# A change to a kernel

A Trainium2 kernel in raw Bass for eight cores. Each change is traced through the code before it is run; then its result is given, and at the end why.

## The inputs

From the reference program:

~~~python
kernel_name = 'mk_vit_tower_d2_tok_img256_r4_ace20c'
~~~

The reference program's inputs, by name, type and shape, before any split over the cores:

~~~text
x: float32 [16, 64, 128, 64]
L0_tok_W: float32 [64, 1152]
L0_attn_w_qkv: float32 [64, 192]
L0_attn_b_qkv: float32 [192]
L0_attn_w_proj: float32 [64, 64]
L0_attn_b_proj: float32 [64]
L0_ffn_gate_w: float32 [64, 16]
L0_ffn_gate_b: float32 [16]
L0_ffn_w1: float32 [16, 64, 128]
L0_ffn_b1: float32 [16, 128]
L0_ffn_w2: float32 [16, 128, 64]
L0_ffn_b2: float32 [16, 64]
L0_ffn_gamma: float32 [64]
L0_ffn_beta: float32 [64]
L1_attn_w_qkv: float32 [192, 64]
L1_attn_w_proj: float32 [64, 64]
L1_attn_b_proj: float32 [64]
L1_ffn_W_fx: float32 [64, 512]
L1_ffn_b_fx: float32 [512]
L1_ffn_W_x: float32 [64, 512]
L1_ffn_b_x: float32 [512]
L1_ffn_W_slice: float32 [64, 64]
L1_ffn_b_slice: float32 [64]
L1_ffn_W_q: float32 [64, 64]
L1_ffn_W_k: float32 [64, 64]
L1_ffn_W_v: float32 [64, 64]
L1_ffn_W_out: float32 [512, 64]
L1_ffn_b_out: float32 [64]
L1_ffn_temperature: float32 [1, 8, 1, 1]
~~~

## The kernel

This version passes the check below. Parts that the changes do not touch are left out, as marked.

~~~python
from contextlib import ExitStack
import numpy as np
import concourse.bass as bass
from concourse import mybir
ALU = mybir.AluOpType
ACT = mybir.ActivationFunctionType
AX = mybir.AxisListType
F32 = mybir.dt.float32
BF16 = mybir.dt.bfloat16
BF = np.dtype("bfloat16")
EPS = 1e-5
CORES = 8
NB = 2
P = 128
C = 64
T = 1024
# ... lines 17 to 21 left out
class Misc:
    def __init__(self, bank):
        self.bank, self.free = bank, None
    def take(self, pe):
        if self.free is not None:
            pe.wait_ge(*self.free)
def wide(v):
    return v.unsqueeze(2).broadcast_to([P, v.shape[1], C])
def dve_centre(dve, x, xc, xsq, sums, squares, sem, at, stages=range(5)):
    for stage in stages:
        if stage:
            dve.wait_ge(sem, at + stage)
# ... lines 34 to 46 left out
class Norm:
    def __init__(self, nc, ctx):
        def sb(n, shape, dt=F32):
            return ctx.enter_context(nc.sbuf_tensor(f"norm_{n}", shape, dt))
        def sem(n):
            return ctx.enter_context(nc.semaphore(f"norm_{n}"))
# ... lines 53 to 55 left out
        self.rest = sb("rest", [P, NT, C])
# ... lines 57 to 86 left out
    def act_x1(self, act, n, k):
# ... lines 88 to 91 left out
        act.activation(self.x12[:, :, 0, :], xn, ACT.Copy).then_inc(self.x1_done, 1)
        act.activation(self.x13[:, :, 0, :], xn, ACT.Copy).then_inc(self.x1_done, 1)
    def pool_split(self, pool, n, k):
        xn = self.split_source(n, k)
        pool.wait_ge(self.x1_done, 2 * k + 2)
        pool.tensor_tensor(self.x12[:, :, 1, :], xn, self.x12[:, :, 0, :], ALU.subtract).then_inc(self.split_done, 1)
        pool.tensor_tensor(self.rest[:], xn, self.x12[:, :, 0, :], ALU.subtract).then_inc(self.split_done, 1)
# ... lines 99 to 110 left out
    def act_keep(self, act, n, k, misc, which):
        xt = (self.xt12, self.xt13)[which][n % 2]
# ... lines 113 to 115 left out
def split3(eng, src, parts, rest, sem, at):
    eng.tensor_copy(parts[0], src).then_inc(sem, 1)
    eng.wait_ge(sem, at + 1)
    eng.tensor_tensor(rest, src, parts[0], ALU.subtract).then_inc(sem, 1)
    eng.wait_ge(sem, at + 2)
    eng.tensor_copy(parts[1], rest).then_inc(sem, 1)
    eng.wait_ge(sem, at + 3)
    eng.tensor_tensor(rest, rest, parts[1], ALU.subtract).then_inc(sem, 1)
    eng.wait_ge(sem, at + 4)
    eng.tensor_copy(parts[2], rest).then_inc(sem, 1)
    eng.wait_ge(sem, at + 5)
# ... lines 127 to 130 left out
def embed_phase(nc, ctx, mem, banks, norm, H, io):
    xs, ab, w18, dft, mw, ii = mem["xs"], mem["ab"], mem["w18"], mem["dft"], mem["mw"], mem["ii"]
    fold = banks[:, 6, :].rearrange("p (o k) -> p o k", o=C)
    halves = banks[:, 0:2, :].rearrange("p h (n v) -> p h n v", n=8)
    idle = banks[:, 5, :]
    both = banks[:, 2:4, :].rearrange("p h (b a c) -> p h b a c", b=NB, a=4)
    def sem(n):
        return ctx.enter_context(nc.semaphore(f"tok_{n}"))
# ... lines 139 to 141 left out
    def sync(sp):
        def step(what, b, arg):
            if what == "load":
                if b == 0:
                    sp.dma_start(w18[:], io["w18"]).then_inc(s_const, 16)
                    sp.dma_start(dft[:], io["dft"]).then_inc(s_const, 16)
                    sp.dma_start(ii[:], io["ii"]).then_inc(s_const, 16)
                for nh, rows in enumerate((slice(0, 9), slice(9, 17))):
                    sp.dma_start(xs[b][:, rows], io["x"][b][:, rows]).then_inc(x_loaded[b][nh], 16)
        return step
    def tensor(pe):
        def keep_warm(n):
            zeros = norm.x12[:].rearrange("p t k c -> p (t k c)")
# ... lines 155 to 217 left out
class AttentionPlan:
    GH = 4
    QT = 4
    def __init__(self, heads, hd, causal, early, parts, lead, fetched, begin, free):
        self.heads, self.hd, self.causal = heads, hd, causal
# ... lines 223 to 226 left out
        self.at = [(k, kt) for k, (_, _, qh) in enumerate(self.units) for kt in range(4 * qh + 4 if causal else NT)]
# ... lines 228 to 232 left out
        self.before = [sum(len(m) for m in self.maxima[:k]) for k in range(len(self.units) + 1)]
# ... lines 234 to 243 left out
    def spread(self, todo, lead, fetched, begin):
# ... lines 245 to 250 left out
        for g in range(len(self.at)):
# ... lines 252 to 258 left out
            while n < len(todo) and owed >= load[n] / 2 and g >= needs[n]:
                owed -= load[n]
                here.append(todo[n])
                n += 1
            owed = min(owed, 0.0) if n < len(todo) and g < needs[n] else owed
            found.append(here)
        return found
    def width(self, g):
        k, kt = self.at[g]
# ... lines 268 to 270 left out
    def last(self, g):
        return g + 1 == len(self.at) or self.at[g + 1][0] != self.at[g][0]
# ... lines 273 to 275 left out
    def ended(self, g):
        return [k for k, last in self.found_by.items() if last == g]
def attention_phase(nc, ctx, mem, banks, misc, norm, H, name, plan, item, io, h_ready, earlier, banks_free):
    heads, hd, causal = plan.heads, plan.hd, plan.causal
    GH, R, PACK, QT, U, STEPS = plan.GH, plan.R, plan.PACK, plan.QT, plan.U, plan.STEPS
    units, maxima, width = plan.units, plan.maxima, plan.width
    SCALE = float(hd) ** -0.5
    PROBS = mem["probs"].shape[1] // GH
    SCORES = 3
    scores_t = banks[:, 0:SCORES, :]
# ... lines 286 to 291 stand in the diff
    xn, xt, qk32, rest, parts = mem["xn"], mem["xt"], mem["qk32"], mem["rest"], mem["parts"]
    yy, yt, ot, rden = mem["yy"], mem["yt"], mem["ot"], mem["rden"]
    mxp, mneg, mrest, mparts_all, mrows = mem["mxp"], mem["mneg"], mem["mrest"], mem["mparts"], mem["mrows"]
    mparts = mparts_all[:].rearrange("p (a k j q) -> p a k j q", a=PACK, k=3, j=GH // PACK)
    ident, identb, mask = mem["ident"], mem["identb"], mem["mask"]
    def sb(n, shape, dt=F32):
        return ctx.enter_context(nc.sbuf_tensor(f"{name}_{n}", shape, dt))
    def sem(n):
        return ctx.enter_context(nc.semaphore(f"{name}_{n}"))
    wqk = sb("wqk", [P, 2, P])
    wv = sb("wv", [P, P])
    wp = sb("wp", [P, P])
# ... lines 304 to 315 stand in the diff
    mrow_ready, mrow_kept, mrow_loaded = sem("mrow_ready"), sem("mrow_kept"), sem("mrow_loaded")
    st_ready, exp_done, pv_done, ot_kept = sem("st_ready"), sem("exp_done"), sem("pv_done"), sem("ot_kept")
    o_ready, den_done, y_done = sem("o_ready"), sem("den_done"), sem("y_done")
    yt_ready, yt_kept, proj_ready, h_done = sem("yt_ready"), sem("yt_kept"), sem("proj_ready"), sem("h_done")
    loads = [(wqk, "wqk"), (wv, "wv"), (wp, "wp"), (bqk, "bqk"), (bv, "bv"), (bp, "bp")]
    if item == 0:
        loads += [(ident, "ident"), (identb, "identb"), (mask, "mask")]
    NCONST = 16 * len(loads)
# ... lines 324 to 330 stand in the diff
            for a in range(PACK):
                q_rows = stack[b, half, 0].rearrange("r (t a) x -> a r t x", a=PACK)[a]
                k_rows = stack[b, half, 1].rearrange("r (t a) x -> a r t x", a=PACK)[a]
                sp.dma_start(qs[b][64 * a:64 * a + R, half], q_rows).then_inc(stack_read[b][half], 16)
                sp.dma_start(ks[b][64 * a:64 * a + R, half, 0:heads].rearrange("p (t a) x -> p t a x", a=PACK)[:, :, a],
                             k_rows).then_inc(stack_read[b][half], 16)
        def send_rows(k):
            b, h0, qh = units[k]
            sp.wait_ge(mrow_kept, k + 1)
            for a in range(PACK):
                r0, t0, n = 64 * a + 6 * hd, h0 // PACK, GH // PACK
                sp.dma_start(qs[b][r0:r0 + 3, qh, t0:t0 + n], mrows[3 * QT * n * a:3 * QT * n * (a + 1), :])\
                  .then_inc(mrow_loaded, 16)
        def step(what, b, arg):
# ... lines 345 to 350 stand in the diff
                                     io["mfill"][side].rearrange("r h (f x) -> f (r h) x", f=2)).then_inc(s_fill, 16)
            elif what == "stack":
                for side in range(1 if POOL_STORES and b == 0 else 2):
                    store(sp, b, arg, side, stack_written[arg])
            elif what == "fetch":
                fetch(b, arg)
            elif what == "rows":
                send_rows(arg)
            elif what == "do":
                for k in plan.ended(b * STEPS + arg - 2):
                    send_rows(k)
            elif what == "end":
                sp.wait_ge(mrow_loaded, 16 * PACK * U * NB)
        return step
    POOL_STORES = item == 0
# ... lines 366 to 372 stand in the diff
            groups = (src[:, 0:3], src[:, 0:2], src[:, 0:1])
# ... lines 374 to 389 stand in the diff
                norm.pool_ln(pool, item + b, arg[0])
            elif what == "stack" and POOL_STORES and b == 0:
                store(pool, b, arg, 1, keys_written[arg])
            elif what == "parts" and arg[1] == "pool":
                split_qk(pool, b, arg[0])
            elif what == "consts":
                if PACK == 2:
                    for i in range(2):
                        pool.memset(qs[i][:].bitcast(F32), 0.0).then_inc(s_zero, 1)
                        pool.memset(ks[i][:].bitcast(F32), 0.0).then_inc(s_zero, 1)
        return step
    def scalar(act_e):
        def maxima_rows(k):
            act_e.wait_ge(mrow_ready, k + 1)
            if k:
                act_e.wait_ge(mrow_loaded, 16 * PACK * k)
            act_e.activation(mrows[:], short[:].bitcast(BF16)[0:GH * 3 * QT, 0:P], ACT.Copy).then_inc(mrow_kept, 1)
        def keep_out(g):
            k = plan.at[g][0]
            act_e.wait_ge(pv_done, g + 1)
            if k:
                act_e.wait_ge(o_ready, k)
            act_e.activation(ot[:], out_t, ACT.Copy).then_inc(ot_kept, 1)
        def exponentials(g):
            w, slot = width(g)[1], g % PROBS
            if g >= PROBS:
                act_e.wait_ge(pv_done, g + 1 - PROBS)
            for j in range(GH):
                n = GH * g + j
                act_e.wait_ge(st_ready, n + 1)
                act_e.activation(probs[:, GH * slot + j, 0:w], scores_t[:, n % SCORES, 0:w], ACT.Exp,
                                 scale=SCALE).then_inc(exp_done, 1)
        def step(what, b, arg):
            if what == "xt":
                act_e.wait_ge(xt_ready, 2 * b + arg + 1)
                src = way(b, arg).bank[:, 0:2 * P].rearrange("p (a c) -> p a c", a=2)
# ... lines 426 to 432 stand in the diff
                act_e.wait_ge(qk_ready, 2 * b + arg + 1)
                src = way(b, arg).bank[:].rearrange("p (e a c) -> p a e c", e=2, a=2)
                half = slice(512 * arg, 512 * arg + 512)
                dst = qk32[:, half].rearrange("p (a e c) -> p a e c", a=2, e=2)
# ... lines 437 to 442 stand in the diff
                g = b * STEPS + arg
                exponentials(g)
                for k in plan.ended(g - 2):
                    maxima_rows(k)
                if g and plan.last(g - 1):
                    keep_out(g - 1)
            elif what == "finish":
                keep_out(NB * STEPS - 1)
            elif what == "yt":
                act_e.wait_ge(yt_ready, b + 1)
                act_e.activation(yt[:], short[:].rearrange("p (a c) -> p a c", a=4), ACT.Copy).then_inc(yt_kept, 1)
        return step
    def tensor(pe):
        K = P if PACK == 2 else R
        fetched = []
        def maximum(k, m):
            b, h0, qh = units[k]
            qt, kh, j, w = maxima[k][m]
            n = plan.before[k] + m
            out, before = banks[:, plan.bank[n], :], plan.bank_before[n]
            if before is not None:
                pe.wait_ge(max_done, before + 1)
# ... lines 465 to 471 stand in the diff
                          ks[b][0:K, kh, hh, 0:w], start=True, stop=not diag)
            if diag:
                r = pe.matmul(out[:, w - P:w], identb[:], mask[:, 0, :], start=False, stop=True)
            r.then_inc(max_ready, 1)
        def maxima_rows(k):
            pe.wait_ge(mpath, 5 * k + 5)
            misc.take(pe)
            pe.transpose(short[:].bitcast(BF16)[0:GH * 3 * QT, 0:P], mparts_all[:], identb[:]).then_inc(mrow_ready, 1)
            misc.free = (mrow_kept, k + 1)
        def products(g):
            k, kt = plan.at[g]
            b, h0, qh = units[k]
            q0, w, _ = width(g)
            pe.wait_ge(exp_done, GH * g + GH)
            if g == 0:
                pe.wait_ge(max_done, plan.early)
# ... lines 488 to 490 left out
            for j in range(GH):
                r = pe.matmul(out_t[32 * j:32 * j + 32, q0 - 512 * qh:512], vv[b][:, kt, h0 + j, :],
                              probs[:, GH * slot + j, 0:w], start=(kt == 0), stop=plan.last(g),
                              skip_group_check=True)
            r.then_inc(pv_done, 1)
        def score(g, j):
            k, kt = plan.at[g]
            b, h0, qh = units[k]
            q0, w, diag = width(g)
            n = GH * g + j
# ... lines 501 to 503 left out
            r = pe.matmul(into, ks[b][0:K, kt // 4, h0 + j, P * (kt % 4):P * (kt % 4) + P],
                          qs[b][0:K, qh, (h0 + j) // PACK, q0 - 512 * qh:512], start=True, stop=not diag)
# ... lines 506 to 508 left out
        def find(g, part):
            for granule in plan.granules(g, part, 4):
                maximum(*granule)
        def step(what, b, arg):
            if what == "xt":
                if b == 0:
                    pe.wait_ge(s_const, NCONST)
                pe.wait_ge(norm.xn_done, 2 * (item + b) + arg + 1)
                way(b, arg).take(pe)
                for a in range(2):
                    t = 4 * arg + 2 * a
                    r = pe.transpose(way(b, arg).bank[:, P * a:P * a + P],
                                     xn[:, t:t + 2, :].rearrange("p a c -> p (a c)"), ident[:])
                r.then_inc(xt_ready, 1)
                way(b, arg).free = (xt_kept, 2 * b + arg + 1)
            elif what == "qk":
                way(b, arg).take(pe)
                for e in range(2):
                    r = pe.matmul(way(b, arg).bank[:, 256 * e:256 * e + 256], wqk[:, e, :],
# ... lines 528 to 533 stand in the diff
                    r = pe.matmul(short[:, P * a:P * a + P], xt[:, a, :], wv[:], start=True, stop=True)
                r.then_inc(v_ready, 1)
                misc.free = (v_kept, b + 1)
            elif what == "max0":
                if arg == 0:
                    opening[1].take(pe)
                    if earlier is not None:
                        pe.wait_ge(*earlier)
                for granule in plan.first[arg]:
                    maximum(*granule)
            elif what == "rows":
                maxima_rows(arg)
            elif what == "do":
                g = b * STEPS + arg
                k, kt = plan.at[g]
# ... lines 549 to 554 left out
                for j in range(GH - 1):
# ... lines 556 to 558 left out
                for ended in plan.ended(g - 2):
# ... lines 560 to 563 left out
                score(g, GH - 1)
# ... lines 565 to 567 left out
            elif what == "sec":
# ... lines 569 to 589 left out
    def vector(dve):
        def maximum(k, m):
# ... lines 592 to 594 left out
            dve.tensor_reduce(mxp[:, k % 4, j, qt % QT, kh:kh + 1], banks[:, plan.bank[n], 0:w], AX.X, ALU.max)\
               .then_inc(max_done, 1)
        def maxima_parts(k, stage):
# ... lines 598 to 600 left out
            if stage == 0:
                dve.wait_ge(max_done, plan.before[k + 1])
                halves = 1 if causal and units[k][2] == 0 else 2
# ... lines 604 to 608 left out
            elif stage == 2:
                r = dve.tensor_tensor(left, neg, mparts[:, :, 0], ALU.subtract)
            elif stage == 3:
                r = dve.tensor_copy(mparts[:, :, 1], left)
            else:
                r = dve.tensor_tensor(mparts[:, :, 2], left, mparts[:, :, 1], ALU.subtract)
            r.then_inc(mpath, 1)
        def step(what, b, arg):
            h = H[:, b]
            if what == "consts":
                if earlier is None:
                    for i in range(2):
                        dve.memset(vv[i][:, :, 0:heads], 0.0).then_inc(v_set, 1)
# ... lines 622 to 624 left out
                for i in range(2):
                    dve.memset(vv[i][:, :, 0:heads, hd:hd + 1], 1.0).then_inc(v_set, 1)
                dve.wait_ge(v_set, 4 if earlier is None else 2)
            elif what == "ln":
# ... lines 629 to 631 left out
                norm.dve_ln(dve, item + b, half, stages, h[:, 4 * half:4 * half + 4])
            elif what == "scale":
                if b:
                    dve.wait_ge(xt_ready, 2 * b)
                elif earlier is not None:
                    dve.wait_ge(*earlier)
                norm.dve_scale(dve, item + b, arg, xn[:, 4 * arg:4 * arg + 4])
            elif what == "bias":
                if b == 0:
                    dve.wait_ge(s_const, NCONST)
# ... lines 642 to 648 stand in the diff
                        vv[b][:, t:t + 4, 0:heads, 0:hd],
                        short[:, C * t:C * t + 4 * C].rearrange("p (t h d) -> p t h d", t=4, h=heads),
                        bv[:].rearrange("p (h d) -> p h d", h=heads).unsqueeze(1).broadcast_to([P, 4, heads, hd]),
                        ALU.add)
                r.then_inc(v_kept, 1)
            elif what == "max0":
                for granule in plan.first[arg]:
                    maximum(*granule)
            elif what == "rows":
                for stage in range(5):
                    maxima_parts(arg, stage)
            elif what == "do":
                g = b * STEPS + arg
                here, ended = plan.granules(g, 0, 1), plan.ended(g - 1)
# ... lines 663 to 668 left out
            elif what == "sec":
                k = b * U + arg
                _, h0, qh = units[k]
                dve.wait_ge(o_ready, k + 1)
                src = short[:].rearrange("p (t j x) -> p t j x", t=4, j=GH)
                dve.reciprocal(rden[:], src[:, :, :, hd]).then_inc(den_done, 1)
                dve.wait_ge(den_done, k + 1)
                y = yy[b][:, 4 * qh:4 * qh + 4, h0 * hd:(h0 + 4) * hd]
                dve.tensor_tensor(y.rearrange("p t (j d) -> p t j d", j=GH), src[:, :, :, 0:hd],
                                  rden[:].unsqueeze(3).broadcast_to([P, 4, GH, hd]), ALU.mult).then_inc(y_done, 1)
            elif what == "proj":
                dve.wait_ge(proj_ready, b + 1)
                dve.wait_ge(bias_added, b + 1)
                dve.tensor_tensor(h, h, short[:].rearrange("p (t c) -> p t c", t=NT), ALU.add).then_inc(h_done, 1)
# ... lines 683 to 686 left out
def moe_phase(nc, ctx, mem, banks, misc, norm, H, item, io, h_ready, banks_free):
# ... lines 688 to 700 left out
    def sem(n):
        return ctx.enter_context(nc.semaphore(f"moe_{n}"))
# ... lines 703 to 715 left out
    def sync(sp):
        def step(what, b, arg):
            if what == "loads":
                sp.wait_ge(*mem["free"])
                for dst, key in small:
                    sp.dma_start(dst[:], io[key]).then_inc(s_const, 16)
                sp.dma_start(w1f[:], io["w1"]).then_inc(s_w1, 16)
                sp.dma_start(w2[:], io["w2"]).then_inc(s_w2, 16)
                sp.dma_start(sel[:], io["sel"]).then_inc(s_w2, 16)
        return step
    def gpsimd(pool):
        def add_pair(b, p):
            if p % 8:
# ... lines 729 to 732 left out
                pool.tensor_tensor(yt[:, half, :], yt[:, half, :], yw[:, p % 2, :], ALU.add).then_inc(pair_added, 1)
# ... lines 734 to 756 left out
    def scalar(a):
        def step(what, b, arg):
# ... lines 759 to 765 left out
            elif what == "gt":
                a.wait_ge(gt_ready, b + 1)
                a.activation(gt[b][:], short[:].bitcast(BF16)[:, 0:512].rearrange("p (t q) -> p t q", t=4),
                             ACT.Copy).then_inc(gt_kept, 1)
            elif what == "do":
# ... lines 771 to 778 left out
                if s % 2:
# ... lines 780 to 783 left out
                    a.activation(ws[:, p % 2, :], wb, ACT.Copy).then_inc(w_kept, 1)
# ... lines 785 to 858 left out
    def vector(dve):
# ... lines 860 to 864 left out
        def largest(b, at, src, k):
            revs = rev[:].unsqueeze(1).broadcast_to([P, NT, E])
            top_wait(b, at, dve.tensor_reduce(top[:, k, :], src[:], AX.X, ALU.max))
            top_wait(b, at + 1, dve.tensor_tensor(tmp[:], src[:], e16(top[:, k, :]), ALU.is_equal))
            top_wait(b, at + 2, dve.tensor_tensor(tmp[:], tmp[:], revs, ALU.mult))
            top_wait(b, at + 3, dve.tensor_reduce(top[:, 2 + k, :], tmp[:], AX.X, ALU.max))
            top_wait(b, at + 4, dve.tensor_tensor(hit[k][:], revs, e16(top[:, 2 + k, :]), ALU.is_equal))
# ... lines 872 to 883 left out
        def step(what, b, arg):
# ... lines 885 to 906 left out
            elif what == "top1":
                largest(b, 7, logit2, 1)
                top_wait(b, 12, dve.tensor_tensor(top[:, 4, :], top[:, 1, :], top[:, 0, :], ALU.subtract))
            elif what == "top2":
                dve.wait_ge(exp_ready, b + 1)
                top_wait(b, 13, dve.tensor_scalar(top[:, 6, :], top[:, 5, :], 1.0, None, ALU.add))
# ... lines 913 to 916 left out
                top_wait(b, 18, dve.tensor_tensor(gate[:], hit[0][:], hit[1][:], ALU.add))
# ... lines 918 to 931 left out
            elif what in ("joined0", "joined1"):
# ... lines 933 to 937 left out
                dve.tensor_tensor(y[:, s], mo, norm.xn[b][:, s, 0:C], ALU.add).then_inc(y_done, 1)
# ... lines 939 to 942 left out
            elif what == "yscale":
# ... lines 944 to 954 left out
                dve.tensor_tensor(H[:, b, s], H[:, b, s], y[:, s], ALU.add).then_inc(h_done, 1)
# ... lines 956 to 966 left out
def slice_phase(nc, ctx, mem, banks, misc, norm, H, item, io, out, h_ready, mem_free, xn_free, maxima_done,
# ... lines 968 to 975 left out
    wxt, wx0, wsl, temp, wfx, pick, wq, wk, wvt, wo, bo, wxs, wxr, wsp, wvo = (
        mem[n] for n in "wxt wx0 wsl temp wfx pick wq wk wvt wo bo wxs wxr wsp wvo".split())
    (mx, ls, es, rs, wn, wt, xw, rn, st, qt, wqk, vo, sa, sx, at, zz, ot, res) = (
        mem[n] for n in "mx ls es rs wn wt xw rn st qt wqk vo sa sx at zz ot res".split())
    ident, identb = mem["ident"], mem["identb"]
    def sem(n):
        return ctx.enter_context(nc.semaphore(f"sl_{n}"))
# ... lines 983 to 1003 left out
    def sync(sp):
        def step(what, b, arg):
            if what == "loads":
                sp.wait_ge(*mem_free)
                for dst, key in loads:
                    sp.dma_start(dst[:], io[key]).then_inc(s_const, 16)
            elif what == "add_h":
                for half in range(2):
                    sp.wait_ge(h_added, 2 * b + half + 1)
# ... lines 1013 to 1015 left out
            elif what == "finish":
                sp.wait_ge(out_written, 32 * NB)
        return step
    def gpsimd(pool):
# ... lines 1020 to 1025 left out
        def step(what, b, arg):
            if what == "loads":
                pool.wait_ge(*mem_free)
                for k, rows in enumerate((xw[:], vo[:])):
                    pool.memset(rows, 0.0).then_inc(zeroed, 1)
# ... lines 1031 to 1036 left out
            elif what == "fold_x":
                pool.wait_ge(s_const, NCONST)
                others = wxt[0:C].rearrange("p h (s c) -> p (h s) c", s=2)[:, :, 0:C - 1]
                pool.tensor_tensor(others, others, wx0[:].unsqueeze(2).broadcast_to([C, 2 * NH, C - 1]),
                                   ALU.subtract).then_inc(less_first, 1)
# ... lines 1042 to 1065 left out
    def scalar(a):
# ... lines 1067 to 1071 left out
        def step(what, b, arg):
# ... lines 1073 to 1078 left out
            elif what == "sums":
                a.wait_ge(zeroed, 5)
                a.wait_ge(xw_ready, b + 1)
                a.activation(xw[0:C + 1], xwp[0:C + 1, :], ACT.Copy).then_inc(xw_kept, 1)
            elif what == "qk":
                a.wait_ge(pe_result, NPE * b + 2)
                a.activation(flat(qt[:]), mb[:, 0:HG // 2], ACT.Copy).then_inc(act_result, 2)
# ... lines 1086 to 1094 left out
            elif what == "turn_p":
                a.wait_ge(pe_result, NPE * b + 5)
                a.activation(flat(at[:]), ma[:, 0:256], ACT.Copy).then_inc(act_result, 2)
            elif what == "spread_out":
                for half, side in enumerate(sides):
                    a.wait_ge(spread_ready, 2 * b + half + 1)
                    a.activation(ot[side], otp[side, :], ACT.Copy).then_inc(ot_kept, 1)
# ... lines 1102 to 1117 left out
    def tensor(pe):
# ... lines 1119 to 1139 left out
        def step(what, b, arg):
# ... lines 1141 to 1183 left out
            elif what == "v_out":
                if b:
                    pe.wait_ge(ot_kept, 2 * b)
                for h in range(NH):
                    side = sides[h % 2]
# ... lines 1189 to 1191 left out
            elif what == "scores":
                pe.wait_ge(act_result, NACT * b + 2)
                for h in range(NH):
                    side = sides[h % 2]
# ... lines 1196 to 1251 left out
    def vector(dve):
        def sums(n):
            dve.wait_ge(es_ready, n + 1)
            dve.tensor_reduce(rs[:, n % 2, 0, :], by_head(es[:, n % 2, :]), AX.X, ALU.add).then_inc(summed, 1)
            dve.wait_ge(summed, 2 * n + 1)
            dve.reciprocal(rs[:, n % 2, 1, :], rs[:, n % 2, 0, :]).then_inc(summed, 1)
        def step(what, b, arg):
# ... lines 1259 to 1302 left out
            elif what == "fold_qk":
                dve.wait_ge(folded, 3)
                dve.tensor_copy(wqk[:], short[:, 0:C]).then_inc(ready_step, 1)
# ... lines 1306 to 1329 left out
def tower_order():
    order = []
    def put(phase, b, *steps):
        for s in steps:
            what, arg = s if isinstance(s, tuple) else (s, None)
            order.append((phase, what, b, arg))
    def spread(phase, b, n, between, first=0):
        at = {}
        for place, side, image, *steps in between:
            at.setdefault(place, []).append((side, image, steps))
        for g in range(first, n):
            for side, image, steps in at.get(g, []):
                put(side, image, *steps)
            put(phase, b, ("do", g))
        for side, image, steps in at.get(n, []):
            put(side, image, *steps)
    def closing(phase, b, *places):
        last = (PLAN0 if phase == "attn0" else PLAN1).U - 1
        return [(places[0], phase, b, ("sec", last)), (places[1], phase, b, "yt"), (places[2], phase, b, "proj")]
    def opening(b, ln_places, *places):
# ... lines 1350 to 1352 left out
    def ln(phase, b, half, *places):
        if len(places) == 1:
            return [(places[0], phase, b, ("ln", (half, range(5))))]
        return [(place, phase, b, ("ln", (half, (stage,)))) for stage, place in enumerate(places)]
    def now(steps):
        for _, phase, b, *what in steps:
            put(phase, b, *what)
    put("attn0", 0, "consts")
    put("tok", 0, "load")
    put("attn0", 0, "loads")
    put("tok", 1, "load")
    put("tok", 0, ("halves", 0), ("halves", 1), "join")
    for stage in range(5):
# ... lines 1366 to 1386 stand in the diff
           (5, 5, 7, 8, 9), 10, 10, 13, 14, 15, 14, 17, 18, 19, 24) + [(9, "attn0", 1, ("sec", 0)),
           (10, "attn0", 1, ("sec", 1)), (18, "attn0", 1, ("sec", 2))])
    put("attn0", 1, "finish")
    spread("moe", 0, 32, closing("attn0", 1, 2, 3, 5) + opening(1,
           (5, 6, 7, 7, 7), 8, 9, 12, 13, 15, 15, 18, 20, 23, 26) + [(10, "attn1", 0, "consts"),
           (23, "moe", 0, "joined0"), (24, "moe", 0, ("yln", 0)), (25, "moe", 0, ("yscale", 0))]
           + ln("attn1", 0, 0, 26) + [(28, "attn1", 0, ("scale", 0)), (30, "attn1", 0, ("xt", 0)),
           (31, "attn1", 0, ("qk", 0)), (31, "attn1", 0, ("parts", (0, "pool")), ("stack", 0))])
# ... lines 1395 to 1401 stand in the diff
           + ln("attn1", 1, 0, 26) + [(26, "attn1", 1, ("scale", 0)), (30, "attn1", 1, ("xt", 0)),
           (31, "attn1", 1, ("qk", 0)), (31, "attn1", 1, ("parts", (0, "dve")), ("stack", 0))])
    put("moe", 1, "finish")
    A = PLAN1.STEPS
# ... lines 1406 to 1412 stand in the diff
           (8, "slice", 0, "x1"), (10, "attn1", 1, ("sec", 0)), (11, "slice", 0, "turn0"), (12, "slice", 0, "turn1"),
           (13, "slice", 0, ("do", 0)), (13, "slice", 0, ("do", 1)), (14, "slice", 0, ("do", 2)),
           (14, "slice", 0, ("do", 3)), (15, "slice", 0, ("do", 4)), (15, "slice", 0, ("do", 5)),
           (16, "slice", 0, ("do", 6))])
    put("attn1", 1, "finish")
    spread("slice", 0, 16, closing("attn1", 1, 7, 8, 9) + ln("slice", 1, 0, 9, 9, 10, 10, 10)
           + ln("slice", 1, 1, 9, 9, 10, 10, 10) + [(10, "slice", 1, "scale"), (10, "slice", 1, "x1"),
           (12, "slice", 0, "bias"), (14, "slice", 1, "turn0"), (15, "slice", 1, "turn1")], 7)
    spread("slice", 1, 16, [(3, "slice", 1, "bias"), (5, "slice", 0, "sums"), (7, "slice", 0, "means"),
           (8, "slice", 0, "qk", "v_out"), (11, "slice", 0, "scores"), (12, "slice", 0, "exps"),
           (13, "slice", 0, "turn_p"), (14, "slice", 0, "outputs"), (16, "slice", 0, "spread_out")])
    put("slice", 1, "tail")
    put("slice", 0, "add_h")
    put("slice", 1, "sums", "means", "qk", "v_out", "scores", "exps", "turn_p", "outputs", "spread_out", "add_h",
        "finish")
    put("attn0", 0, "end")
    put("attn1", 0, "end")
# ... lines 1430 to 1432 left out
PLAN0 = AttentionPlan(8, 8, True, early=28, parts=7, lead=5, fetched=(13, 15), begin=0, free=(4, 5, 6))
PLAN1 = AttentionPlan(4, 16, False, early=52, parts=26, lead=3, fetched=(3, 10), begin=3, free=(4, 5))
def room(tensors, names=None):
    words = 0
    for name, kept in tensors.items():
        if names is None or name in names:
            for t in kept if isinstance(kept, list) else [kept]:
                words += int(np.prod(t.shape[1:])) * mybir.dt.size(t.dtype) // 4 + 8
    return words
def vit_tower_kernel(nc, io, out):
    with ExitStack() as ctx:
        def sb(n, shape, dt=F32, scope=ctx):
            return scope.enter_context(nc.sbuf_tensor(n, shape, dt))
        H = sb("h", [P, NB, NT, C])
        banks = ctx.enter_context(nc.psum_tensor("banks", [P, 8, 512], F32))
# ... lines 1448 to 1450 left out
        with ExitStack() as scope:
            tok = dict(xs=[sb(f"tok_x{i}", [P, 17, 4, C], scope=scope) for i in range(2)],
# ... lines 1453 to 1507 left out
            attn["qs"] = [sb(f"attn_qs{i}", [P, 2, 4, T // 2], BF16, scope) for i in range(2)]
            attn["ks"] = [sb(f"attn_ks{i}", [P, 2, 8, T // 2], BF16, scope) for i in range(2)]
# ... lines 1510 to 1558 left out
def _rows(v, n=128):
    return np.broadcast_to(v, (n, v.shape[0]))
def _padded(w, rows=128):
    out = np.zeros((rows, w.shape[1]), np.float32)
    out[:w.shape[0]] = w
    return out
def _twice_on_diagonal(w):
    out = np.zeros((128, 128), np.float32)
    out[:64, :64] = w
    out[64:, 64:] = w
    return out
def _tok_arrays(x, W):
    B = x.shape[0]
    xe = np.concatenate([x, np.repeat(x[:, :, -1:], 8, 2)], 2)
    f, t = np.arange(9)[:, None], np.arange(16)[None]
    dft = np.concatenate([np.cos(2 * np.pi * f * t / 16), -np.sin(2 * np.pi * f * t / 16)]) / 4
    w = np.zeros((FOLDS * FOLD, 18, 64), np.float32)
    w[:64] = W.reshape(64, 18, 64)
    dft = dft.reshape(18, 2, 2, 4).transpose(0, 2, 1, 3).reshape(18, 2, 8).astype(np.float32)
    diagonal = np.zeros((FOLD, 18, 2, FOLD, 8), np.float32)
    for o in range(FOLD):
        diagonal[o, :, :, o] = dft
    return dict(x=xe.reshape(B, 64, 17, 2, 4, 64).transpose(0, 3, 1, 2, 4, 5).reshape(B, 128, 17, 4, 64),
                w18=w.reshape(FOLDS, FOLD * 18, 64).transpose(1, 0, 2),
                dft=diagonal.reshape(FOLD * 18, 2, FOLD * 8),
                ii=np.concatenate([np.eye(64, dtype=np.float32)] * 2))
def _attn_arrays(w_qkv, b_qkv, w_proj, b_proj, heads, hd):
    C = 64
    def by_channel(w):
        return w.reshape(w.shape[0], heads, hd).transpose(0, 2, 1).reshape(w.shape[0], C)
    qk = np.concatenate([by_channel(w_qkv[:, :C]), by_channel(w_qkv[:, C:2 * C])], 1)
    wqk = np.zeros((128, 2, 128), np.float32)
    wqk[:64, 0] = qk
    wqk[64:, 1] = qk
    b = b_qkv[None]
    i = np.arange(128)
# ... lines 1595 to 1601 stand in the diff
def _moe_arrays(gate_w, gate_b, w1, b1, w2, b2, gamma, beta):
    w1t = w1.transpose(1, 0, 2)
    b2rows = np.zeros((128, 2, 64), np.float32)
    sel = np.zeros((128, 2, 8, 128), BF)
    for h in range(2):
        for k in range(3):
            b2rows[64 * h + 16 * k:64 * h + 16 * k + 16, h] = b2
            for e in range(16):
                sel[64 * h + 16 * k + e, h, e // 2, 64 * (e % 2):64 * (e % 2) + 64] = 1
    return dict(w1=np.concatenate([w1t, w1t], 0), b1=b1.T, w2=w2.transpose(1, 0, 2), b2=b2rows,
                gw=np.concatenate([gate_w, gate_w], 0), gb=_rows(gate_b), gamma=_rows(gamma), beta=_rows(beta),
                rev=_rows(16 - np.arange(16, dtype=np.float32)), sel=sel,
                ii=np.concatenate([np.eye(64, dtype=np.float32)] * 2), identb=np.eye(128).astype(BF))
def _slice_arrays(W_fx, b_fx, W_x, b_x, W_slice, b_slice, W_q, W_k, W_v, W_out, b_out, temperature):
    wx = W_x.reshape(64, 8, 64).transpose(2, 1, 0)
    wxt = np.zeros((65, 8, 2, 64), np.float32)
    wxt[:64, :, :, :63] = wx[:, :, None, 1:]
    wxt[:64, :, :, 63] = b_x.reshape(8, 64).T[:, :, None]
    wxt[64, :, :, 63] = 1
    wx0 = np.repeat(wx[:, :, 0], 2, 1)
    pick = np.zeros((128, 64), np.float32)
    pick[64], pick[EPS_ROW] = 1, 1e-5
    return dict(wxt=wxt.reshape(65, 8, 128), wx0=wx0,
                wsl=np.concatenate([W_slice, b_slice[None]]), temp=_rows(temperature.reshape(8)),
                wfx=_padded(np.concatenate([W_fx, b_fx[None]])).reshape(128, 8, 64),
                wq=W_q.T, wk=W_k.T, wvt=W_v.T, wo=W_out.reshape(8, 64, 64).transpose(1, 0, 2),
                bo=_rows(b_out), pick=pick, ident=np.eye(128, dtype=np.float32),
                identb=np.eye(128).astype(BF))
def kernel(**inputs):
    import concourse.bacc as bacc
    from concourse.bass_utils import run_bass_kernel_spmd
    a = {name: np.asarray(v) for name, v in inputs.items()}
    def group(prefix, names):
        return [a[prefix + n] for n in names.split()]
    w_qkv1, w_proj1, b_proj1 = group("L1_attn_", "w_qkv w_proj b_proj")
    phases = dict(
        tok=_tok_arrays(a["x"], a["L0_tok_W"]),
        attn0=_attn_arrays(*group("L0_attn_", "w_qkv b_qkv w_proj b_proj"), 8, 8),
        moe=_moe_arrays(*group("L0_ffn_", "gate_w gate_b w1 b1 w2 b2 gamma beta")),
        attn1=_attn_arrays(w_qkv1.T, np.zeros(192, np.float32), w_proj1.T, b_proj1, 4, 16),
        slice=_slice_arrays(*group("L1_ffn_", "W_fx b_fx W_x b_x W_slice b_slice W_q W_k W_v W_out b_out "
                                   "temperature")))
    nc = bacc.Bacc("TRN2", target_bir_lowering=False, num_devices=CORES)
    shared, io = {}, {}
    for phase, named in phases.items():
        io[phase] = {}
        for n, v in named.items():
            shape = v.shape if (phase, n) != ("tok", "x") else (v.shape[0] // CORES,) + v.shape[1:]
            shared[f"{phase}_{n}_dram"] = np.ascontiguousarray(v)
            io[phase][n] = nc.dram_tensor(f"{phase}_{n}_dram", shape, mybir.dt.from_np(v.dtype),
# ... lines 1652 to 1658 left out
~~~

## The check

Each version is built for the chip and then run in the instruction-level simulator with its race detector on. The run must end, and the outputs must be finite and agree with the reference within bounds. A version can fail by a data race, a semaphore race, a deadlock, NaN or inf, wrong values, a read of memory that it has not written, or a refusal by the build. The simulator fills memory that was never written with NaN and refuses most reads of bytes that still belong to an earlier tile. The race detector takes semaphore waits and drains, with what follows from them, as order. Queue order serves between TensorE's matmuls and transposes, except in the row-tile case below; on another engine it does not order a compute instruction's write after an earlier compute instruction's read, whatever the distance. It also counts as data races, when nothing orders them, two engines on one PSUM bank and 32-partition quadrant, reads included; two matmuls from different row tiles of one tiling mode into one bank and quadrant; and two Pool instructions in which different Q7 cores both read or both write the same 16 partitions, the cores being counted from each operand's start partition. A wait on an engine's compute instruction covers its earlier compute instructions. Most reads of SBUF or PSUM bytes last written under another tensor's name are refused, padding included.

## Change 1, to the kernel above

~~~diff
--- before.py
+++ after.py
@@ -286,6 +286,10 @@
     out_t = banks[:, 6, :]
     short = misc.bank
     opening = [misc, Misc(banks[:, 4, :]) if item == 0 else misc]
+    EXPAND = item == 0
+    EX_BANKS = (5, 6, 4)
+    def expanded_here(b, half):
+        return EXPAND and b == 0 and half == 0
     def way(b, half):
         return misc if b else opening[half]
     qs, ks, vv, probs = mem["qs"], mem["ks"], mem["vv"], mem["probs"]
@@ -304,12 +308,16 @@
     bqk = sb("bqk", [P, 1])
     bv = sb("bv", [P, C])
     bp = sb("bp", [P, C])
+    if EXPAND:
+        pickq = sb("pickq", [P, heads // 2, 3, P], BF16)
+        ones3 = sb("ones3", [P, 1])
+        s_pick, ex_ready, ex_act, ex_dve = sem("pick"), sem("ex_ready"), sem("ex_act"), sem("ex_dve")
     stack = nc.dram_tensor(f"{name}_stack", [NB, 2, 2, R, heads, T // 2], BF16, kind="Internal").ap()
     s_const, s_fill, s_zero = sem("const"), sem("fill"), sem("zero")
     bias_added, v_set = sem("bias_added"), sem("v_set")
     xt_ready, xt_kept = sem("xt_ready"), sem("xt_kept")
     qk_ready, qk_kept, v_ready, v_kept = sem("qk_ready"), sem("qk_kept"), sem("v_ready"), sem("v_kept")
-    parted, stack_written = sem("parted"), [sem(f"stack_written{half}") for half in range(2)]
+    parted, stack_written = [sem(f"parted{half}") for half in range(2)], [sem(f"stack_written{half}") for half in range(2)]
     keys_written = [sem(f"keys_written{half}") for half in range(2)] if item == 0 else []
     stack_read = [[sem(f"stack_read{i}_{half}") for half in range(2)] for i in range(NB)]
     max_ready, max_done, mpath = sem("max_ready"), sem("max_done"), sem("mpath")
@@ -324,7 +332,7 @@
     def sync(sp):
         def fetch(b, half):
             wait_stored(sp, b, half)
-            if b == 0 and half == 0:
+            if b == 0 and half == (1 if EXPAND else 0):
                 sp.wait_ge(s_fill, 32 * NB)
                 if PACK == 2:
                     sp.wait_ge(s_zero, 4)
@@ -345,6 +353,9 @@
             if what == "loads":
                 for dst, key in loads:
                     sp.dma_start(dst[:], io[key]).then_inc(s_const, 16)
+                if EXPAND:
+                    sp.dma_start(pickq[:], io["pickq"]).then_inc(s_pick, 16)
+                    sp.dma_start(ones3[:], io["ones3"]).then_inc(s_pick, 16)
                 for side in range(2):
                     for i in range(NB):
                         sp.dma_start(stack[i, :, side, 6 * hd:R].rearrange("f r h x -> f (r h) x"),
@@ -366,7 +377,7 @@
     def store(eng, b, half, side, written):
         src = parts[64 * side:64 * side + 64, :, 512 * half:512 * half + 512]
         rows = stack[b, half, side, 0:6 * hd].rearrange("(g d) h t -> (d h) g t", d=hd)
-        eng.wait_ge(parted, 8 * b + 4 * half + 4)
+        eng.wait_ge(parted[half], 4 * b + 4)
         if side == 0:
             groups = (src[:, 0:1].broadcast_to([64, 3, 512]), src[:, 1:2].broadcast_to([64, 2, 512]), src[:, 2:3])
         else:
@@ -374,16 +385,21 @@
         for at, group in zip((slice(0, 3), slice(3, 5), slice(5, 6)), groups):
             eng.dma_start(rows[:, at], group).then_inc(written, 16)
     def wait_stored(eng, b, half):
-        if POOL_STORES:
+        if expanded_here(b, half):
+            eng.wait_ge(ex_ready, heads)
+            return
+        if POOL_STORES and half:
             eng.wait_ge(keys_written[half], 48)
-        eng.wait_ge(stack_written[half], 96 * (b + 1) - (48 if POOL_STORES else 0))
+        eng.wait_ge(stack_written[half], 96 * (b + 1) - (0 if not EXPAND else 48 if half else 96))
+    def expand_plan(u):
+        return [(side, t) for t in (2 * u, 2 * u + 1) for side in (1, 0)]
     def split_qk(eng, b, half):
-        s, at = slice(512 * half, 512 * half + 512), 8 * b + 4 * half
+        s, at = slice(512 * half, 512 * half + 512), 4 * b
         eng.wait_ge(qk_kept, 4 * b + 2 * half + 2)
-        eng.tensor_tensor(parts[:, 1, s], qk32[:, s], parts[:, 0, s], ALU.subtract).then_inc(parted, 1)
-        eng.tensor_tensor(rest[:, s], qk32[:, s], parts[:, 0, s], ALU.subtract).then_inc(parted, 1)
-        eng.wait_ge(parted, at + 2)
-        eng.tensor_tensor(parts[:, 2, s], rest[:, s], parts[:, 1, s], ALU.subtract).then_inc(parted, 2)
+        eng.tensor_tensor(parts[:, 1, s], qk32[:, s], parts[:, 0, s], ALU.subtract).then_inc(parted[half], 1)
+        eng.tensor_tensor(rest[:, s], qk32[:, s], parts[:, 0, s], ALU.subtract).then_inc(parted[half], 1)
+        eng.wait_ge(parted[half], at + 2)
+        eng.tensor_tensor(parts[:, 2, s], rest[:, s], parts[:, 1, s], ALU.subtract).then_inc(parted[half], 2)
     def gpsimd(pool):
         def step(what, b, arg):
             if what == "ln" and 4 in arg[1]:
@@ -426,7 +442,7 @@
                 act_e.activation(xt[:, 2 * arg:2 * arg + 2], src, ACT.Copy).then_inc(xt_kept, 1)
             elif what == "qk":
                 if b:
-                    act_e.wait_ge(parted, 8 * b - 4 + 4 * arg)
+                    act_e.wait_ge(parted[arg], 4 * b)
                     wait_stored(act_e, b - 1, arg)
                 if b == 0:
                     act_e.wait_ge(s_const, NCONST)
@@ -437,6 +453,18 @@
                 top = parts[:, 0, half].rearrange("p (a e c) -> p a e c", a=2, e=2)
                 act_e.activation(dst, src, ACT.Identity, bias=bqk[:, 0:1]).then_inc(qk_kept, 1)
                 act_e.activation(top, src, ACT.Identity, bias=bqk[:, 0:1]).then_inc(qk_kept, 1)
+            elif what == "expand":
+                for i, (side, t) in enumerate(expand_plan(arg)):
+                    if side:
+                        act_e.wait_ge(s_pick, 32)
+                        act_e.wait_ge(s_zero, 4)
+                        act_e.wait_ge(ex_ready, 4 * arg + i + 1)
+                        act_e.activation(ks[0][0:C, 0, 2 * t], banks[0:C, EX_BANKS[(4 * arg + i) % 3], :], ACT.Identity,
+                                         bias=ones3[0:C, 0:1]).then_inc(ex_act, 1)
+                    elif t % 2 == 0:
+                        act_e.wait_ge(ex_ready, 4 * arg + i + 1)
+                        act_e.activation(qs[0][:, 0, t], banks[:, EX_BANKS[(4 * arg + i) % 3], :], ACT.Copy)\
+                             .then_inc(ex_act, 1)
             elif what == "rows":
                 maxima_rows(arg)
             elif what == "do":
@@ -465,7 +493,13 @@
             hh = h0 + j
             diag = causal and kh == qt // 4
             for half in (qt // QT, kh):
-                if (b, half) not in fetched:
+                if expanded_here(b, half):
+                    if (b, half, h0) not in fetched:
+                        u = h0 // GH
+                        pe.wait_ge(ex_act, 3 * u + 3)
+                        pe.wait_ge(ex_dve, 3 * u + 3)
+                        fetched.append((b, half, h0))
+                elif (b, half) not in fetched:
                     pe.wait_ge(stack_read[b][half], 16 * 2 * PACK)
                     fetched.append((b, half))
             r = pe.matmul(out[:, 0:w], qs[b][0:K, qt // QT, hh // PACK, P * (qt % QT):P * (qt % QT) + P],
@@ -528,6 +562,22 @@
                                   xt[:, 2 * arg:2 * arg + 2].rearrange("p a c -> p (a c)"), start=True, stop=True)
                 r.then_inc(qk_ready, 1)
                 way(b, arg).free = (qk_kept, 4 * b + 2 * arg + 2)
+            elif what == "expand":
+                pe.wait_ge(parted[0], 4)
+                pe.wait_ge(s_pick, 32)
+                opening[1].take(pe)
+                if arg:
+                    pe.wait_ge(max_done, plan.before[arg])
+                for i, (side, t) in enumerate(expand_plan(arg)):
+                    n, rows = 4 * arg + i, slice(C * side, C * side + C)
+                    if n >= 3:
+                        was = n - 3
+                        pe.wait_ge(ex_act, (0, 1, 2, 3, 3, 4, 5, 6, 6)[was + 1])
+                        pe.wait_ge(ex_dve, (0, 1, 1, 2, 3, 4, 4, 5, 6)[was + 1])
+                    for k in range(3):
+                        r = pe.matmul(banks[:, EX_BANKS[n % 3], :], pickq[rows, t, k, :], parts[rows, k, 0:512],
+                                      start=(k == 0), stop=(k == 2))
+                    r.then_inc(ex_ready, 1)
             elif what == "v":
                 misc.take(pe)
                 for a in range(4):
@@ -642,7 +692,18 @@
                 dve.tensor_tensor(h, h, bp[:].unsqueeze(1).broadcast_to([P, NT, C]), ALU.add).then_inc(bias_added, 1)
             elif what == "parts" and arg[1] == "dve":
                 split_qk(dve, b, arg[0])
-            elif what == "v":
+            elif what == "expand":
+                for i, (side, t) in enumerate(expand_plan(arg)):
+                    if side:
+                        dve.wait_ge(s_pick, 32)
+                        dve.wait_ge(s_zero, 4)
+                        dve.wait_ge(ex_ready, 4 * arg + i + 1)
+                        dve.tensor_scalar(ks[0][C:P, 0, 2 * t + 1], banks[C:P, EX_BANKS[(4 * arg + i) % 3], :],
+                                          ones3[C:P, 0:1], None, ALU.add).then_inc(ex_dve, 1)
+                    elif t % 2:
+                        dve.wait_ge(ex_ready, 4 * arg + i + 1)
+                        dve.tensor_copy(qs[0][:, 0, t], banks[:, EX_BANKS[(4 * arg + i) % 3], :]).then_inc(ex_dve, 1)
+            elif what == "v_add":
                 dve.wait_ge(v_ready, b + 1)
                 for t in range(0, NT, 4):
                     r = dve.tensor_tensor(
@@ -1366,21 +1427,22 @@
         put("attn0", 0, ("ln", (0, (stage,))), ("ln", (1, (stage,))))
     put("attn0", 0, ("scale", 0), ("scale", 1))
     put("tok", 1, ("halves", 0))
-    put("attn0", 0, ("xt", 0), ("xt", 1), ("qk", 0), ("qk", 1), ("parts", (0, "dve")), ("stack", 0),
-        ("parts", (1, "dve")), ("stack", 1), ("fetch", 0), ("fetch", 1), "v", "bias")
-    put("tok", 1, ("halves", 1), "join")
+    put("attn0", 0, ("xt", 0), ("xt", 1), ("qk", 0), ("qk", 1), "v", ("parts", (0, "dve")), ("expand", 0),
+        ("parts", (1, "pool")), ("stack", 1), ("fetch", 1))
     for i in range(len(PLAN0.first)):
         put("attn0", 0, ("max0", i))
         for k, end in PLAN0.first_ends.items():
             if i == end:
-                put("attn0", 0, ("rows", k))
+                put("attn0", 0, ("rows", k), ("expand", 1), "v_add")
+                put("tok", 1, ("halves", 1), "join")
+                put("attn0", 0, "bias")
     put("moe", 0, "loads")
     A = PLAN0.STEPS
     spread("attn0", 0, A, ln("attn0", 1, 0, 4, 4, 5, 5, 6) + ln("attn0", 1, 1, 4, 4, 5, 5, 6)
            + [(7, "attn0", 1, ("scale", 0), ("scale", 1)), (8, "attn0", 1, ("xt", 0)),
            (9, "attn0", 1, ("qk", 0), ("parts", (0, "pool")), ("stack", 0)), (10, "attn0", 1, ("xt", 1)),
            (11, "attn0", 1, ("fetch", 0), ("qk", 1), ("parts", (1, "pool")), ("stack", 1)),
-           (12, "attn0", 1, "v", "bias"), (13, "attn0", 1, ("fetch", 1)), (6, "attn0", 0, ("sec", 0)),
+           (12, "attn0", 1, "v", "v_add", "bias"), (13, "attn0", 1, ("fetch", 1)), (6, "attn0", 0, ("sec", 0)),
            (13, "moe", 0, "weights"), (10, "attn0", 0, ("sec", 1)), (17, "attn1", 0, "loads"),
            (18, "attn0", 0, ("sec", 2))])
     spread("attn0", 1, A, closing("attn0", 0, 2, 3, 4) + opening(0,
@@ -1395,7 +1457,7 @@
     spread("moe", 1, 32, [(4, "attn1", 0, ("fetch", 0)), (4, "moe", 0, "joined1"), (4, "moe", 0, ("yln", 1)),
            (5, "moe", 0, ("yscale", 1))] + ln("attn1", 0, 1, 5) + [(7, "attn1", 0, ("scale", 1)),
            (9, "attn1", 0, ("xt", 1)), (10, "attn1", 0, ("qk", 1)), (10, "attn1", 0, ("parts", (1, "dve"))),
-           (10, "attn1", 0, ("stack", 1)), (11, "attn1", 0, "v"), (12, "attn1", 0, ("fetch", 1)),
+           (10, "attn1", 0, ("stack", 1)), (11, "attn1", 0, "v", "v_add"), (12, "attn1", 0, ("fetch", 1)),
            (13, "attn1", 0, "bias"), (22, "moe", 1, "joined0"), (24, "moe", 1, ("yln", 0)),
            (25, "moe", 1, ("yscale", 0))] + [(MAXIMA_AT[i], "attn1", 0, ("max0", i)) for i in range(len(PLAN1.first))]
            + [(MAXIMA_AT[end] + 3, "attn1", 0, ("rows", k)) for k, end in PLAN1.first_ends.items()]
@@ -1406,7 +1468,7 @@
     spread("attn1", 0, A, [(0, "attn1", 1, ("fetch", 0)), (1, "moe", 1, "joined1"), (1, "moe", 1, ("yln", 1)),
            (3, "moe", 1, ("yscale", 1))] + ln("attn1", 1, 1, 3) + [(4, "attn1", 1, ("scale", 1)),
            (5, "attn1", 1, ("xt", 1)), (6, "attn1", 1, ("qk", 1)), (6, "attn1", 1, ("parts", (1, "dve"))),
-           (6, "attn1", 1, ("stack", 1)), (7, "attn1", 1, "v", "bias"), (8, "attn1", 1, ("fetch", 1)),
+           (6, "attn1", 1, ("stack", 1)), (7, "attn1", 1, "v", "v_add", "bias"), (8, "attn1", 1, ("fetch", 1)),
            (8, "slice", 0, "loads"), (14, "slice", 0, "fold_x"), (11, "attn1", 0, ("sec", 0))])
     spread("attn1", 1, A, [(0, "slice", 0, "fold_v", "fold_qk", "weights")] + closing("attn1", 0, 2, 3, 4)
            + ln("slice", 0, 0, 5, 6, 6, 6, 7) + ln("slice", 0, 1, 5, 5, 6, 6, 7) + [(7, "slice", 0, "scale"),
@@ -1595,7 +1657,17 @@
     ahead = np.where(i[None, :] > i[:, None], np.float32(-1e30), np.float32(0))
     fill = np.zeros((2, 3, heads, 1024), BF)
     fill[1] = 1
-    return dict(wqk=wqk, wv=_twice_on_diagonal(w_qkv[:, 2 * C:]), wp=_twice_on_diagonal(w_proj),
+    pick = np.zeros((2, hd, heads, heads // 2, 3, 2, 8, 8), BF)
+    ones3 = np.zeros((2, 64, 1), np.float32)
+    ones3[:, 6 * hd:6 * hd + 3] = 1
+    if hd == 8:
+        for side, groups in enumerate(((0, 0, 0, 1, 1, 2), (0, 1, 2, 0, 1, 0))):
+            for g, k in enumerate(groups):
+                for h in range(heads):
+                    for d in range(hd):
+                        pick[side, d, h, h // 2, k, h % 2, g, d] = 1
+    extra = dict(pickq=pick.reshape(128, heads // 2, 3, 128), ones3=ones3.reshape(128, 1)) if hd == 8 else {}
+    return dict(extra, wqk=wqk, wv=_twice_on_diagonal(w_qkv[:, 2 * C:]), wp=_twice_on_diagonal(w_proj),
                 bqk=np.concatenate([by_channel(b[:, :C]), by_channel(b[:, C:2 * C])], 1).reshape(128, 1),
                 bv=_rows(b_qkv[2 * C:]), bp=_rows(b_proj), ident=np.eye(128, dtype=np.float32),
                 identb=np.eye(128).astype(BF), mask=np.stack([ahead, ahead.T], 1).astype(BF), mfill=fill)
~~~

### Trace

1. Hunks in order.
   - Setup: `EXPAND` for item 0, with `EX_BANKS = (5, 6, 4)`.
   - New `pickq`, `ones3` and semaphores `s_pick`, `ex_ready`, `ex_act`, `ex_dve`; `parted` becomes one semaphore per half.
   - `fetch`: the fill/zero wait moves to half 1 for item 0.
   - SP loads `pickq` and `ones3` on `s_pick`.
   - `store`, `wait_stored`, `split_qk`: new counts; image 0 half 0 is no longer stored.
   - ACT: changed `qk` wait, and a new `expand` that writes `ks[0]` and `qs[0]`.
   - PE: a new fetched condition in `maximum`, and a new `expand` of 8 groups into banks 5, 6, 4.
   - DVE: a new `expand`; the old `v` step is renamed `v_add`.
   - `tower_order`: `v` moves before the splits, `expand 0` follows, and `expand 1`, `v_add`, the rest of `tok 1` and `bias` go inside the `max0` loop, after `rows`. The other schedules get `"v", "v_add"`.
   - Host: `pick` and `ones3` arrays.

2. Is the expansion's layout right? A q row is `(side, d, h)`, as `by_channel` orders it, and the output column is `64*(h%2) + 8*g + d`. The stack store used `(g d)` rows with q parts 0,0,0,1,1,2 and k parts 0,1,2,0,1,0; `pick` carries the same tuples. `ones3` is 1 at rows 48 to 50 of each half, matching `fill[1] = 1`, and q gets zeros there. Even heads land on partitions 0 to 63 and odd heads on 64 to 127, as `ks_rows` did with `[:, :, a]`. The values agree.

3. Are the counts in the PE tables right? `expand_plan(0)` is (1,0), (0,0), (1,1), (0,1). ACT serves n = 0, 1, 2 and DVE serves n = 0, 2, 3, so each unit adds 3 to both. Cumulative ACT is 1,2,3,3,4,5,6,6 and DVE is 1,1,2,3,4,4,5,6. For n = 3, `was` = 0 gives waits 1 and 1; n = 4 (`was` = 1) gives 2 and 1; n = 7 (`was` = 4) gives 4 and 4. Each bank is drained before it is rewritten. This also orders the two row tiles (rows 0 to 63 and 64 to 127), which otherwise may not share a bank; the preceding reads completed after the earlier matmuls.

4. Do ACT and DVE collide on a bank? For side 1 ACT reads `banks[0:C]` and DVE reads `banks[C:P]`. The Trainium skill's PSUM page guards by bank and quadrant, and these quadrants differ. For side 0 one engine reads all of it. The operands start at partition 64 on input, scalar and output alike. `s_zero` at 4 orders the memsets before both writers, and later q writes on the same engine follow that wait.

5. `split_qk`: with `at = 4*b`, image 0 adds 1 + 1 + 2 = 4, and image 1 waits for 6 and ends at 8. ACT at b = 1 waits for `parted[arg]` at 4, so half 0's change of engine is ordered. `store` waits 4 or 8 per half. Image 0 half 0 never stores, so `stack_written[0]` reaches 96 after image 1 and the formula gives 192 - 96 = 96; half 1 gives 48 then 144, with 48 from Pool. Consistent.

6. The per-engine order around the first maxima is next. The printed order is: `xt`, `qk`, `"v"`, `("parts", (0, "dve"))`, `("expand", 0)`, half 1's split and fetch, then `max0` steps, then at the end of unit 0 `("rows", k), ("expand", 1), "v_add"`. Each engine's step function handles its share in this order; the driver that walks it is left out.

7. PE's share: `v` writes `short` and sets `misc.free = (v_kept, b + 1)`, which is (`v_kept`, 1). `expand 0` takes only `opening[1]`, the bank 4 object, and leaves `misc.free` alone. `max0` at arg 0 also takes only `opening[1]`. So `misc.free` is still (`v_kept`, 1) when PE reaches `rows 0`.

8. In `rows 0` PE runs `pe.wait_ge(mpath, 5 * k + 5)`, then `misc.take(pe)`, which emits `wait_ge(v_kept, 1)`, before the transpose into `short`. Who raises `v_kept`? `r.then_inc(v_kept, 1)`, now under DVE's `what == "v_add"`.

9. DVE's share: `rows 0` runs the five `maxima_parts` stages and raises `mpath` to 5. Then `expand 1` starts with i = 0, side 1, and waits `ex_ready >= 4 * 1 + 0 + 1 = 5`. Only after all of `expand 1` comes `v_add`.

10. Who raises `ex_ready` to 5? One `r.then_inc(ex_ready, 1)` per group: `expand 0` gives 4 on PE, and the fifth comes from PE's `expand 1`, which is queued behind PE's `rows 0`. Could DVE's `v_add` for image 0 sit anywhere earlier? The only printed placement with phase `attn0`, image 0 is the one after `("expand", 1)`. The old order had DVE's `v` before every `max0`, so this wait used to be met already.

11. The cycle is therefore: PE `rows 0` waits for `v_kept` 1; DVE `v_add` would raise it but stands behind DVE `expand 1`; that waits for `ex_ready` 5; PE `expand 1` would raise it but stands behind PE `rows 0`. Could another engine break it? ACT's `expand 1` also waits for `ex_ready` 5, and its `rows 0` waits for `mrow_ready`, which needs PE's transpose. Nothing else increments `v_kept` or `ex_ready`.

12. Does it depend on timing? No: the counts are fixed and both queues are in order. The lines forming `plan.first_ends` are left out, but the `max0` loop holds the only placements of image 0's `expand 1` and `v_add`, so an entry there always emits the three steps in the blocking order.

13. Remaining places. The moved `tok 1` steps stay within banks 0 to 3 against maxima whose banks come from left-out lines; they stand after the blocked steps. `pickq` adds 3072 bytes per partition; the total cannot be formed. The loads of `pickq` and `ones3` are covered by `s_pick` at 32.

14. Weighing: values, tables and bank guards hold. The wait cycle between PE and DVE at `rows 0` and `expand 1` is certain on every schedule and is met before any later doubt. The forecast is a deadlock.

Verdict before the run: it deadlocks (chance of passing: 4 in 100).

### Result

The version deadlocked.

~~~text
DeadlockException: Deadlock detected!
simulate(): machine quiescent with 13 timeline(s) still parked — deadlock:
  Core 0: DVE waits for PE, PE waits for DVE.
  Core 0: DVE is stuck at I-5299 (TensorScalarPtr, kernel.py:701): attn0_ex_ready (Sem121) is 4 and must be >= 5. PE I-1990 (Matmult, kernel.py:578) would add 1, but comes 6 instructions after I-1981, where PE is stuck; 3 more instructions would add to it.
  Core 0: PE is stuck at I-1981 (Matmult, kernel.py:513): attn0_v_kept (Sem134) is 0 and must be >= 1. DVE I-5308 (TensorTensor, kernel.py:709) would add 1, but comes 5 instructions after I-5299, where DVE is stuck; 1 more instruction would add to it.
  Core 0: SP is stuck at I-87 (DMACopy, ker
~~~

## Trying a fix

Trace steps 8 to 11 found it: DVE at `attn0_ex_ready` 4 of 5, PE at `attn0_v_kept` 0 of 1; the cut SP line is not needed. DVE needs `v_add` before `("expand", 1)`; ahead of `rows` keeps both changed orders. Other printed `v_add` places directly follow `v`.

~~~diff
--- before.py
+++ after.py
@@ -1434,5 +1434,5 @@
         for k, end in PLAN0.first_ends.items():
             if i == end:
-                put("attn0", 0, ("rows", k), ("expand", 1), "v_add")
+                put("attn0", 0, "v_add", ("rows", k), ("expand", 1))
                 put("tok", 1, ("halves", 1), "join")
                 put("attn0", 0, "bias")
~~~

`v_add` needs only `v_ready` 1, which PE raises before `expand 0`, so `v_kept` reaches 1 before `rows 0` takes `short` and PE can go on to `expand 1`. No count or space changes. The risk is what the deadlock hid: `tok 1` after `expand 1` may write banks still read by the expansion or the maxima, through left-out lines that may carry too few waits. That leaves the outcome near even. Chance of passing: 56 in 100.

The patched version passed the check.

The run confirms that raising `v_kept` before `rows 0` takes the bank frees both engines; the patched version was not run on a chip. The patch cures the fault: `v_add` now stands only behind work that can finish. It gives up running `v_add` after DVE's `rows 0` and `expand 1`. The expansion and the moved `tok 1` steps stay. The forecast's doubt about those steps was a guess at left-out lines; no race showed.

## Why change 1 failed

A bank's next taker waits for the semaphore recorded in its `free`, so the work that raises it must not be queued behind a wait that only work after that take can meet. The rule comes from `misc.take` and the in-order queues. Before the change one DVE step `v`, placed ahead of image 0's `max0` steps, raised `v_kept` in time. A chip would hang too (not run): the Trainium skill's page on debugging hangs lists unsatisfiable semaphore waits as a cause.

The trace in hindsight. The forecast was right, and by the real cause; steps 7 to 11 decided it.

One slip: step 2's "`ks_rows`" is printed as `k_rows`, and the `[:, :, a]` stands on the `ks[b]` side of that `dma_start`. Recounted and right: the cumulative ACT and DVE counts, the table entries for n = 3, 4 and 7, 96 and 144 for `stack_written`, and 3072 bytes for `pickq`.

Step 13 left the moved `tok 1` banks and the space total open. Its "banks 0 to 3" goes past the print: `embed_phase` also names `idle` on bank 5 and `fold` on bank 6, and the lines that use them are left out. The patched version keeps those moves and `pickq`, and passed, so the check objects to neither. Steps 6 and 12 read the order through left-out lines, the driver and `plan.first_ends`; the instruction order in the message bears that reading out.

To carry over. When one schedule step is split into a producer half and a consumer half, check every bank's recorded free condition: the engine work that raises that semaphore must not be queued behind a wait that is met only by work queued after the bank's next take.
